# A change to a kernel

A Trainium2 kernel in Tile. Each change is traced through the code before it is run; then its result is given, and at the end why.

## The inputs

From the reference program:

~~~python
kernel_name = 'mk_xattn_ffn_d2_seqx_r4_1a9d7b'
~~~

The reference program's inputs, by name, type and shape:

~~~text
x: float32 [4, 512, 512]
ctx_1024: float32 [4, 512, 256]
L0_xattn_in_proj_w: float32 [512, 256]
L0_xattn_conv_w: float32 [512, 4]
L0_xattn_conv_b: float32 [512]
L0_xattn_x_proj_w: float32 [48, 512]
L0_xattn_dt_proj_w: float32 [512, 16]
L0_xattn_dt_proj_b: float32 [512]
L0_xattn_A_log: float32 [512, 16]
L0_xattn_D: float32 [512]
L0_ffn_gate_weight: float32 [64, 512]
L0_ffn_gate_up_proj: float32 [64, 384, 512]
L0_ffn_down_proj: float32 [64, 512, 192]
L0_ffn_similarity: float32 [64, 64]
L1_xattn_Wq: float32 [512, 2048]
L1_xattn_Wk: float32 [256, 2048]
L1_xattn_Wv: float32 [256, 2048]
L1_xattn_Wo: float32 [2048, 512]
L1_xattn_gq: float32 [128]
L1_xattn_gk: float32 [128]
L1_ffn_w1: float32 [2048, 512]
L1_ffn_w2: float32 [512, 2048]
~~~

## The kernel

This version passes the check below. Parts that the changes do not touch are left out, as marked.

~~~python
from contextlib import ExitStack
import concourse.bass as bass
import concourse.tile as tile
from concourse import mybir
from concourse._compat import with_exitstack
from concourse.masks import make_identity
# ... lines 7 to 12 stand in the diff
AF = mybir.ActivationFunctionType
ALU = mybir.AluOpType
AX = mybir.AxisListType
PSUM = bass.MemoryType.PSUM
DRAM = bass.MemoryType.DRAM
P = 128
B, S, DM = 4, 512, 512
NT = B * S // P
NC = DM // P
# ... lines 22 to 25 left out
E, TOPK, SEL, FI = 64, 8, 4, 192
THRESH = 0.5
FL = FI - P
# ... lines 29 to 36 left out
NOV = (B * S * TOPK - (ROOM[-1] - P + 1)) // P
H, HD = 16, 128
HG = 4
KEYS_LATE = [(b, h) for b in (2, 3) for h in range(8, H)]
DH = 2048
RESET = 1e30
MAGIC = 12582912.0
class Common:
# ... lines 45 to 53 left out
    def gains(self, w):
        nc, pool = self.nc, self.pool
        g = pool.tile([HD, 2], F32, name="gains")
        nc.gpsimd.dma_start(g[:, 0:1], w["gq"])
        nc.gpsimd.dma_start(g[:, 1:2], w["gk"])
        self.gkq = pool.tile([HD, 1], F32, name="gkq")
        nc.gpsimd.tensor_tensor(self.gkq, g[:, 0:1], g[:, 1:2], ALU.mult)
        nc.gpsimd.tensor_scalar(self.gkq, self.gkq, HD ** -0.5, None, ALU.mult)
def rsqrt(nc, pool, out, v, tag):
    shape = list(out.shape)
    r = pool.tile(shape, F32, name=f"rs_r_{tag}", tag=f"rs_r_{tag}")
    t = pool.tile(shape, F32, name=f"rs_t_{tag}", tag=f"rs_t_{tag}")
    nc.scalar.activation(t, v, AF.Sqrt)
    nc.vector.reciprocal(r, t)
    nc.vector.tensor_tensor(t, r, r, ALU.mult)
    nc.vector.tensor_tensor(t, t, v, ALU.mult)
    nc.vector.tensor_scalar(t, t, -0.5, 1.5, ALU.mult, ALU.add)
    nc.vector.tensor_tensor(out, r, t, ALU.mult)
def layernorm_stats(nc, pool, xs, tag):
# ... lines 73 to 75 left out
        st = pool.tile([P, 6], F32, name=f"st_{tag}", tag=f"st_{tag}")
# ... lines 77 to 81 left out
    rsqrt(nc, pool, rstd, ve, tag)
# ... lines 83 to 95 left out
class Stats:
    def __init__(self, cm, x_all, pool, work):
        self.cm, self.x_all, self.work = cm, x_all, work
        self.all = [pool.tile([P, 2, 4], F32, name=f"s_all{i}") for i in range(NT // 2)]
        self.rstd, self.nmr = ([t[:, :, k] for t in self.all] for k in (2, 3))
    def pair(self, i):
# ... lines 102 to 109 left out
        gp.tensor_tensor(rstd, rstd, self.cm.half.to_broadcast([P, 2]), ALU.pow)
        gp.tensor_tensor(nmr, mv[:, :, 0], rstd, ALU.mult)
        gp.tensor_scalar(nmr, nmr, -1.0, None, ALU.mult)
class Gate:
    W = E + SEL
    def __init__(self, cm, x_all, w, dr, const, work, rows, turned, psum, stats):
        self.cm, self.x_all, self.dr, self.stats = cm, x_all, dr, stats
        self.work, self.rows, self.turned, self.psum = work, rows, turned, psum
# ... lines 118 to 123 left out
    def norm(self, t):
        nc = self.nc
        n, i = divmod(t, 2)
        xn = self.s[t] = self.rows.tile([P, DM], F32, name="g_xn")
        nc.scalar.activation(xn, self.x_all[:, t, :], AF.Identity,
                             bias=self.stats.nmr[n][:, i:i + 1],
                             scale=self.stats.rstd[n][:, i:i + 1])
        nc.sync.dma_start(self.dr["xn"][t * P:(t + 1) * P, :], xn)
    def turn(self, t):
        xn = self.s[t]
        pt = self.s[t] = self.turned.tile([P, NC, P], F32, name="g_pt", tag="pt")
        for c in range(NC):
            self.nc.tensor.transpose(pt[:, c, :], xn[:, c * P:(c + 1) * P], self.cm.ident)
    def take(self, t):
        if t % 2 == 0:
            self.s["xT"] = self.work.tile([P, NC, 2, P], F32, name="g_xT")
        self.nc.scalar.copy(self.s["xT"][:, :, t % 2, :], self.s.pop(t))
# ... lines 141 to 146 left out
    def turn_logits(self, t):
        nc = self.nc
        lT = self.work.tile([E, 2, P], F32, name="g_lT")
        nc.scalar.copy(lT, self.s.pop("plT").rearrange("e (a t) -> e a t", a=2))
# ... lines 151 to 153 left out
    def exps(self, t):
        nc, pl = self.nc, self.s.pop("pl")
        nmx = self.work.tile([P, 2], F32, name="g_nmx")
        nc.vector.tensor_reduce(nmx, pl, AX.X, ALU.max, negate=True)
        for a in range(2):
            z = self.s[t - 1 + a] = self.work.tile([P, 3, self.W], F32, name=f"g_z{a}")
            nc.gpsimd.memset(z[:, 0, E:], 2.0)
            nc.gpsimd.memset(z[:, 1, E:], 0.0)
            nc.scalar.activation(z[:, 0, 0:E], pl[:, a, :], AF.Exp, bias=nmx[:, a:a + 1])
# ... lines 163 to 175 left out
def ssm_phase(ctx, cm, x_all, w, kv, router_stats):
    tc, nc = cm.tc, cm.nc
    pool = {n: ctx.enter_context(tc.tile_pool(name=f"a_p{n}", bufs=n)) for n in (1, 2, 3, 4, 5)}
    cp = ctx.enter_context(tc.tile_pool(name="a_const", bufs=1))
    small = ctx.enter_context(tc.tile_pool(name="a_small", bufs=2))
    dp = ctx.enter_context(tc.tile_pool(name="a_dram", bufs=1, space=DRAM))
    ps = ctx.enter_context(tc.tile_pool(name="a_ps", bufs=1, space=PSUM))
    py = ctx.enter_context(tc.tile_pool(name="a_py", bufs=1, space=PSUM))
# ... lines 184 to 191 left out
    st = {}
    def load_ctx(b, again=False):
# ... lines 194 to 198 left out
        st[b] = dict(ctx=t, u=[], gz=[], delta=[], du=[], bb=[], cb=[],
                     mv=small.tile([P, NC, 2], F32, name="mv"))
    winT = cp.tile([P, KC, DM], F32, name="winT")
# ... lines 202 to 213 left out
    for at, rows_ in ((slice(0, DR), slice(0, DR)), (slice(R // 2, R), slice(DR, DR + 2 * DS))):
# ... lines 215 to 264 left out
        nc.scalar.activation(u, pin, AF.Identity, bias=vecs["conv_b"][:, c:c + 1],
                             scale=vecs["conv_w"][:, c, DC - 1:])
# ... lines 267 to 354 left out
    def values(b, n, Wv):
        g, kc = divmod(n, S // P)
        pv = pvs[b, n] = ps.tile([P, HG * HD], F32, name="pv")
        at = slice(kc * P, (kc + 1) * P)
        for k in range(KC):
            nc.tensor.matmul(pv, st[b]["ctx"][:, k, at], Wv[:, k, :], start=k == 0,
                             stop=k == KC - 1)
# ... lines 362 to 375 left out
    def decays(q, early=False):
        if q < len(seq) and q not in dAs:
# ... lines 378 to 380 left out
            for j in range(2):
                n = 2 * i + j
                nc.scalar.activation(dAs[q][:, j, :], st[b]["delta"][c], AF.Exp,
# ... lines 384 to 400 left out
    def sums(q):
# ... lines 402 to 411 left out
    def direct(b, c):
        st[b]["Du"] = pool[1].tile([P, S], F32, name="Du")
        nc.scalar.activation(st[b]["Du"], st[b]["u"][c], AF.Copy, scale=vecs["D"][:, c:c + 1])
# ... lines 415 to 420 left out
    def take_gate(b, c):
        s = st[b]
        s["gzT"] = pool[1].tile([P, NC, P], F32, name="gzT")
        nc.scalar.copy(s["gzT"], s["pgz"])
# ... lines 425 to 429 left out
    def ahead(b, s):
# ... lines 431 to 434 left out
        if s == 20 and b + 1 < B:
            load_ctx(b + 1)
        if s == 20 and b + 1 == B:
# ... lines 438 to 448 left out
    def ahead_ends(b, s):
        if s in (22, 28):
            decays((b - 1) * SL + s + 2, early=True)
        if 0 < s < 21:
            c, j = divmod(s - 1, 5)
# ... lines 454 to 462 left out
    keys = Keys(cm, w, kv, cm.k_small, lambda n: pool[1].tile([P, S], F32, name=f"k_{n}"),
# ... lines 464 to 476 left out
    for b in range(B - 1):
# ... lines 478 to 480 left out
    last_q = (B - 1) * SL
    for h in range(H):
# ... lines 483 to 516 left out
    for q, (b, c, i) in enumerate(seq):
        inputs(q + 2)
        ahead_of = b + 1 < B and q % 2 == 0 and q > 0
# ... lines 520 to 532 left out
        if q % SL == 8 and b + 1 < B:
# ... lines 534 to 543 left out
        if b + 1 < B:
# ... lines 545 to 549 left out
        if q % 2:
            values((b + 1) % B, q % SL // 2, wvs[q // 8])
        elif q > 0 and not ahead_of:
            take_values(*last)
        last = (b + 1) % B, q % SL // 2
        sums(q - 1)
# ... lines 556 to 560 left out
        if b + 1 < B:
# ... lines 562 to 565 left out
    sums(len(seq) - 1)
# ... lines 567 to 571 left out
    result(B - 1, NC - 1)
def bmid(ap, n):
    return ap.unsqueeze(1).to_broadcast([ap.shape[0], n, ap.shape[1]])
@with_exitstack
def moe_phase(ctx, cm, x_all, w, kv, dr, router_stats, out):
    tc, nc = cm.tc, cm.nc
    order = ctx.enter_context(ExitStack())
    order.enter_context(tc.manual_schedule())
    ssm_phase(cm, x_all, w, kv, router_stats)
    keep = ctx.enter_context(tc.tile_pool(name="b_keep", bufs=1))
    dp = ctx.enter_context(tc.tile_pool(name="b_dram", bufs=1, space=DRAM))
    y_dram = dp.tile([ROWS[E], DM], F32, name="y_dram")
# ... lines 584 to 591 stand in the diff
    tern = Ternary(cm, keep, w)
# ... lines 593 to 598 stand in the diff
            route(cm, x_all, w, dr, router_stats, r, more, late, keys, ex)
            ctx_k = ex.run(tern, more, late, keys, kv)
        order.close()
        many = nc.values_load(r["many"][0:1, 0:1], min_val=0, max_val=NOV)
        with tc.If(many > 0):
            rest(cm, x_all, w, dr["xn"], z_dram, r, many)
    with tc.manual_schedule():
        attend(cm, x_all, w, kv, y_dram, r["wk"], r["pos"], tern, late, ctx_k, keys.wk, out)
# ... lines 607 to 612 left out
def combine_slot(cm, pool, x_all, y_dram, wk, pos, t, k):
    nc = cm.nc
    yg = gather(nc, pool, "yg", DM, y_dram[:, :], pos[:, t, k:k + 1])
# ... lines 616 to 618 left out
def route(ctx, cm, x_all, w, dr, router_stats, r, more, late, keys, ex):
    tc, nc = cm.tc, cm.nc
    cp = ctx.enter_context(tc.tile_pool(name="r_const", bufs=1))
# ... lines 622 to 633 left out
    def iota(shape, name, pattern, mult=0, dtype=I32, long=False):
        t = late.tile(shape, dtype, name=name, tag="hq") if long else cp.tile(shape, dtype, name=name)
        gp.iota(t, pattern=pattern, base=0, channel_multiplier=mult)
        return t
    def cast(t, name, dtype=F32):
        f = c[name] = cp.tile(list(t.shape), dtype, name=name)
        act.copy(f, t)
# ... lines 641 to 650 left out
    def made(name, shape, pattern, mult=0, dtype=F32):
        casts.append((iota(shape, f"{name}_i", pattern, mult, long=name == "bias"), name, dtype))
# ... lines 653 to 657 left out
    def lanes():
        c["lanes"] = cp.tile([E, P], F16, name="lanes")
        act.copy(c["lanes"], c["lane"][0:E, :].to_broadcast([E, P]))
    def rows_16():
        c["col"] = iota([P, 3, E, 2], "col", [[1, 3], [16, E], [0, 2]], dtype=I16)
    def lanes_16():
        c["lin"] = iota([P, P, 2], "lin", [[1, P], [0, 2]], dtype=I16)
# ... lines 665 to 668 left out
    left = [(1, h) for h in list(range(H // 2, H)) + list(range(5, H // 2))]
    left += [(b, h) for b in (2, 3) for h in range(5, H // 2)]
    banks = dict(pk="k", kpss="k")
    def load_keys():
        gp.dma_start(k_ctx, w["ctxT"][:, S:2 * S].rearrange("(k p) s -> p k s", p=P))
        keys.load(H // 2, H, late, "hid", gp)
        keys.load(5, H // 2, more, "slot_tmp", gp)
        load_ctx(2, more, "wt")
# ... lines 677 to 681 left out
    def key_row(n):
        if n == "sq":
            return cp.tile([P, S], F32, name="k_sq")
        if not kTs:
            t = late.tile([P, 2, S], F32, name="k_kT", tag="hq")
# ... lines 687 to 697 left out
    m48 = r["m48"] = more.tile([P, NT, 2, E], F16, name="m48")
    mT = late.tile([E, NT, P], F16, name="mT", tag="Th")
# ... lines 700 to 702 left out
    def count(t):
# ... lines 704 to 707 left out
        h, i = divmod(t, HALF)
# ... lines 709 to 711 left out
    def take_mask(h):
        act.copy(mT[:, h * HALF:(h + 1) * HALF, :], c["mT", h])
    def mapping():
        def col(a, name):
# ... lines 716 to 718 left out
            vec.tensor_reduce(s, d, AX.X, ALU.add)
# ... lines 720 to 746 left out
        r["map"] = more.tile([E, E], F32, name="map")
        vec.tensor_copy(r["map"], c["map"])
    chosen = r["chosen"] = more.tile([P, NT, E], F16, name="chosen")
# ... lines 750 to 755 left out
    def add_half():
        with nc.allow_low_precision("whole numbers up to 8"):
            vec.tensor_reduce(half_sum, chosen[:, 0:HALF, :].rearrange("p t e -> p e t"), AX.X, ALU.add)
    def ranks(h):
# ... lines 760 to 762 left out
        pe.matmul(pr.rearrange(f), c["onesb"], c["bias"].rearrange(f), start=True, stop=False,
# ... lines 764 to 772 left out
    codes = r["codes"] = more.tile([P, NT, E], F32, name="codes")
    top = r["top"] = more.tile([P, NT, TOPK], F32, name="slot_codes")
    def code(h):
        at = slice(h * HALF, (h + 1) * HALF)
# ... lines 777 to 780 left out
    col = cp.tile([P, NT, TOPK], I16, name="slot_col")
    lin = cp.tile([P, NT, TOPK], I16, name="slot_lin")
    def decode(h):
        at = slice(h * HALF, (h + 1) * HALF)
        v = p2.tile([P, HALF, TOPK], I32, name="v")
        vec.tensor_scalar(v, top[:, at, :], -1.0, None, ALU.add)
        for out, op, by in ((col, ALU.arith_shift_right, 7), (lin, ALU.bitwise_and, P - 1)):
            t = p2.tile([P, HALF, TOPK], I32, name="v2")
            vec.tensor_scalar(t, v, by, None, op)
            vec.tensor_copy(out[:, at, :], t)
    def onehots(t):
        def equal(name, numbers, made, n):
            pool, tag = (p3, "g_xn") if name == "ol" else (p2, "g_xT")
            o = pool.tile([P, SL // 2, n, 2], F16, name=name, tag=tag)
            k = numbers[:, t, :].rearrange("p (a b) -> p a b", b=2).unsqueeze(2)
            vec.tensor_tensor(o, k.to_broadcast([P, SL // 2, n, 2]),
                              made.unsqueeze(1).to_broadcast([P, SL // 2, n, 2]), ALU.is_equal)
# ... lines 798 to 801 left out
        act.activation(ot, ol, AF.Copy, scale=c["tok"][:, t:t + 1])
# ... lines 803 to 814 left out
    def places():
# ... lines 816 to 821 left out
        ks = cp.tile([E, E], F32, name="keys")
# ... lines 823 to 826 left out
        c["at"] = cp.tile([E, E], F16, name="at")
        vec.tensor_scalar(c["at"], c["e"][0:E, :], place, None, ALU.is_equal)
# ... lines 829 to 833 left out
        vec.tensor_copy(r["widx"], rows)
# ... lines 835 to 845 left out
        vec.tensor_copy(r["tok"], pk)
# ... lines 847 to 943 left out
class Keys:
    KC = CTX // P
    KB = S // P
    def __init__(self, cm, w, kv, small, row, psum, ctx, direct=None):
        self.cm, self.nc, self.w, self.kv = cm, cm.nc, w, kv
        self.small, self.row, self.psum, self.ctx, self.direct = small, row, psum, ctx, direct
# ... lines 950 to 960 left out
        ctx, at = self.ctx(b)
# ... lines 962 to 966 left out
    def evict(self):
# ... lines 968 to 970 left out
        sq, kT = self.row("sq"), self.row("kT")
        self.nc.scalar.activation(sq, pk, AF.Square)
        self.nc.scalar.activation(kT, pk, AF.Copy, scale=self.cm.gkq)
        self.nc.sync.dma_start(self.kv["k"][b, h], kT)
        self.pk, self.sq = None, (b * H + h, sq)
    def squares(self):
        if self.sq is None:
            return
        i, sq = self.sq
# ... lines 980 to 983 left out
        self.sq, self.pss = None, (i, pss)
    def take(self):
# ... lines 986 to 988 left out
        if self.direct is None:
            ms = self.small.tile([P, self.KB], F32, name="k_ms")
        else:
            ms, self.direct = self.direct[:, 0:self.KB], self.direct[:, self.KB:]
        self.nc.scalar.activation(ms, pss, AF.Copy, bias=EPS, scale=1.0 / HD)
# ... lines 994 to 1002 left out
class Expert:
    def __init__(self, cm, wp, sp, yp, ps, pg, po, w, xn_dram):
        self.cm, self.nc = cm, cm.nc
        self.wp, self.sp, self.yp, self.ps, self.pg, self.po = wp, sp, yp, ps, pg, po
# ... lines 1007 to 1055 left out
    def down(self, s, outs):
        nc, n, h, wd, W = self.nc, s["n"], s["h"], s["wd"], DM // 2
        rows = [slice(j * P, j * P + m) for j, m in enumerate(n)]
        halves = slice(0, FL), slice(FL, P)
        narrow = len(n) == 3 and n[2] <= P // 2
        wide = n[:2] if narrow else n
        pos = [self.po.tile([P, DM], F32, name="po") for _ in n]
# ... lines 1063 to 1086 left out
class Experts:
    def __init__(self, cm, w, dr, y_dram, r, wp):
        self.cm, self.w, self.dr, self.y_dram, self.r, self.wp = cm, w, dr, y_dram, r, wp
        self.st = [{} for _ in range(E)]
# ... lines 1091 to 1102 left out
    def run_in(self, ctx, tern, more, late, keys, kv):
        cm, ex, st = self.cm, self.ex, self.st
        tc = cm.tc
        ex.sp = ctx.enter_context(tc.tile_pool(name="e_s", bufs=2))
        ex.yp = ctx.enter_context(tc.tile_pool(name="e_y", bufs=3))
        ex.ps = ctx.enter_context(tc.tile_pool(name="e_ps", bufs=2, space=PSUM))
        ex.pg = ctx.enter_context(tc.tile_pool(name="e_pg", bufs=3, space=PSUM))
        ex.po = ctx.enter_context(tc.tile_pool(name="e_po", bufs=3, space=PSUM))
        tp = ctx.enter_context(tc.tile_pool(name="e_t", bufs=2))
        ctx_k = late_contexts(keys, self.w, late)
        slots, norms = slot_tasks(cm, self.dr, kv, self.r, more, ex.ps)
# ... lines 1114 to 1116 left out
        held = []
# ... lines 1118 to 1147 left out
def slot_tasks(cm, dr, kv, r, pool, ps):
# ... lines 1149 to 1152 left out
    wt = r["weights"] = pool.tile([P, NT, E], F32, name="wt", tag="wt")
# ... lines 1154 to 1196 left out
    def weigh(n):
        if n == 0:
            vec.tensor_tensor(wt, wt, r["m48"][:, :, 0, :], ALU.mult)
        elif n == 1:
# ... lines 1201 to 1203 left out
            vec.reciprocal(s, s)
            vec.tensor_tensor(wt, wt, s.unsqueeze(2).to_broadcast([P, NT, E]), ALU.mult)
    def remap(q):
        at = slice(q * NC, (q + 1) * NC)
# ... lines 1208 to 1211 left out
        act.copy(wT, pt)
        def left():
# ... lines 1214 to 1216 left out
            act.copy(wt[:, at, :], pw)
# ... lines 1218 to 1230 left out
    def weight(k, n):
        if n == 0:
            vec.tensor_tensor(tmp, codes, top[:, :, k:k + 1].to_broadcast([P, NT, E]),
# ... lines 1234 to 1236 left out
        else:
            vec.tensor_reduce(r["wk"][:, :, k:k + 1], tmp, AX.X, ALU.add)
# ... lines 1239 to 1244 left out
    KB = S // P
    late = {b * H + h for b, h in KEYS_LATE}
    cols = []
    for k in range(B * H + 1):
        if k < B * H and k not in late:
            if not cols or cols[-1][1] < k * KB:
                cols.append([k * KB, k * KB])
            cols[-1][1] += KB
    n = sum(c1 - c0 for c0, c1 in cols)
    def key_norms(step):
        if step == 0:
            c["rk"] = pool.tile([P, n], F32, name="krk")
            at = 0
            for c0, c1 in cols:
                nc.sync.dma_start(c["rk"][:, at:at + c1 - c0], kv["ms"][:, c0:c1])
                at += c1 - c0
        elif step == 1:
            rsqrt(nc, pool, c["rk"], c["rk"], "k")
            return lambda: None
        else:
# ... lines 1265 to 1268 left out
            act.copy(rows[0:a1 - a0, :], pt[0:a1 - a0, :])
            at = 0
            for c0, c1 in cols:
                lo, hi = max(at, a0), min(at + c1 - c0, a1)
                if lo < hi:
                    nc.sync.dma_start(kv["r"][c0 + lo - at:c0 + hi - at, :],
# ... lines 1275 to 1283 left out
def rest(ctx, cm, x_all, w, xn_dram, z_dram, r, many):
    tc, nc = cm.tc, cm.nc
    vec, gp = nc.vector, nc.gpsimd
    cp = ctx.enter_context(tc.tile_pool(name="o_const", bufs=1))
    p2 = ctx.enter_context(tc.tile_pool(name="o_p2", bufs=2))
    shape = [P, NT, TOPK]
    def iota(shape, name, pattern, mult=0, dtype=F32):
        t = cp.tile(shape, I32, name=f"o_{name}_i")
# ... lines 1292 to 1299 left out
    tokf = iota([P, NT], "tok", [[P, NT]], mult=1)
    lane = iota([P, 1], "lane", [[0, 1]], mult=1)
    tok = cp.tile([P, NOV], I32, name="o_tok")
    widx = cp.tile([P, NOV], I32, name="o_widx")
    with tc.tile_pool(name="o_ps", bufs=1, space=PSUM) as ps:
# ... lines 1305 to 1327 left out
        v = cp.tile(shape, I32, name="o_v")
        vec.tensor_scalar(v, r["top"], -1.0, None, ALU.add)
        ei, ri = (cp.tile(shape, I32, name=f"o_{n}i") for n in "er")
# ... lines 1331 to 1336 left out
        for k in range(TOPK):
            oh = p2.tile([P, NT, E], F32, name="o_oh")
            vec.tensor_tensor(oh, ef[:, :, k:k + 1].to_broadcast([P, NT, E]), bmid(iota_e, NT),
                              ALU.is_equal)
            for out, what in ((row, bmid(shifts, NT)), (over, bmid(rooms, NT)),
                              (wo, r["weights"])):
                sel = p2.tile([P, NT, E], F32, name="o_sel")
                vec.tensor_tensor(sel, oh, what, ALU.mult)
                vec.tensor_reduce(out[:, :, k:k + 1], sel, AX.X, ALU.add)
# ... lines 1346 to 1355 left out
        pos = cp.tile(shape, I32, name="o_pos")
        vec.tensor_copy(pos, rowz)
        rowi = cp.tile(shape, I32, name="o_rowi")
        vec.tensor_copy(rowi, row)
        parts = []
        for name, op, by in (("blk", ALU.arith_shift_right, 7), ("lin", ALU.bitwise_and, P - 1)):
            ti = cp.tile(shape, I32, name=f"o_{name}_i")
# ... lines 1363 to 1376 left out
        vec.tensor_copy(tok, ptok)
# ... lines 1378 to 1384 left out
        vec.tensor_copy(widx, rows)
    zero = cp.tile([P, DM], F32, name="o_zero")
# ... lines 1387 to 1393 left out
    with tc.For_i(0, many, 1) as i:
        at = wp.tile([P, 2], I32, name="o_at")
        vec.tensor_copy(at[:, 0:1], tok[:, bass.ds(i, 1)])
        vec.tensor_copy(at[:, 1:2], widx[:, bass.ds(i, 1)])
        s = ex.load(at[:, 1:2], [at[:, 0:1]])
        ex.turn_x(s, 0)
        for m in range(3):
            ex.gate_up(s, m)
        ex.down(s, [z_dram[bass.ds(i * P, P), :]])
    combine(cm, x_all, z_dram, wo, pos)
# ... lines 1404 to 1410 stand in the diff
        self.ws = [keep.tile([P, 1], F32, name=f"ws{n}") for n in (1, 2)]
    def tasks(self, pool, ps):
        cm, nc = self.cm, self.cm.nc
        L = NC * DH // (2 * NC)
        def load(n, c):
            t = pool.tile([P, L], F32, name="wf")
            if n == 0:
                nc.sync.dma_start(t, self.w["w1T"][c // 2 * P:(c // 2 + 1) * P,
                                                   c % 2 * L:(c % 2 + 1) * L])
            else:
                k = L // DM
# ... lines 1422 to 1430 left out
        def add(n, c):
            nc.vector.tensor_reduce(self.part[n][:, c:c + 1], ready.pop(0), AX.X, ALU.add,
                                    apply_absolute_value=True)
            fetch()
        def mean(n):
            one = pool.tile([P, 1], F32, name="wone")
            nc.vector.tensor_reduce(one, self.part[n], AX.X, ALU.add)
            def left():
                pm = ps.tile([P, 1], F32, name="pm", tag="pt")
                nc.tensor.matmul(pm, cm.ones, one, start=True, stop=True)
                nc.vector.tensor_scalar(self.mean[n], pm, 1.0 / (DM * DH), EPS, ALU.mult, ALU.max)
                nc.vector.reciprocal(self.ws[n], self.mean[n])
            return left
        def round_(n, c):
# ... lines 1445 to 1451 stand in the diff
        for n in range(2):
            calls += [(add, n, c) for c in range(2 * NC)] + [(mean, n)]
            calls += [(round_, n, c) for c in range(2 * NC)]
        return [lambda f=f, a=a: f(*a) for f, *a in calls]
def quantize(nc, out, t, scale):
    nc.vector.tensor_scalar(t, t, scale, MAGIC, ALU.mult, ALU.add)
    nc.gpsimd.tensor_scalar(out, t, -MAGIC, 1.0, ALU.add, ALU.mult)
@with_exitstack
def attend(ctx, cm, x_all, w, kv, y_dram, wk, pos, tern, late, ctx_k, wk_k, out):
    tc, nc = cm.tc, cm.nc
    pool = {n: ctx.enter_context(tc.tile_pool(name=f"c_p{n}", bufs=n)) for n in (1, 2, 3, 4, 7)}
    small = ctx.enter_context(tc.tile_pool(name="c_small", bufs=3))
    pmm = ctx.enter_context(tc.tile_pool(name="c_pmm", bufs=3, space=PSUM))
    psc = ctx.enter_context(tc.tile_pool(name="c_psc", bufs=2, space=PSUM))
    ptr = ctx.enter_context(tc.tile_pool(name="c_ptr", bufs=2, space=PSUM))
    pav = ctx.enter_context(tc.tile_pool(name="c_pav", bufs=1, space=PSUM))
    W4 = HG * HD
    KB = S // P
    NG4 = H // HG
    half = pool[1].tile([P, HG], F32, name="half")
    nc.vector.memset(half, -0.5)
    groups = [(b, g) for b in range(B) for g in range(NG4)]
    heads = [(b, g, h) for b, g in groups for h in range(HG)]
    xnTs, st = {}, {}
    ks, vs, eTs, oTs, es = {}, {}, {}, {}, {}
    rows = [(t, k) for t in range(NT) for k in range(TOPK)]
    ygs = []
    def fetch(n, into=None):
        for _ in range(n):
            t, k = rows.pop(0)
            yg = pool[4].tile([P, DM], F32, name="yg") if into is None else into
# ... lines 1483 to 1491 left out
    def stats(t, name):
        sts = small.tile([P, 6], F32, name=f"st_{name}")
        nc.vector.bn_stats(sts, x_all[:, t, :])
        mv = small.tile([P, 2], F32, name=f"mv_{name}")
        nc.vector.bn_aggr(mv, sts)
        ve = small.tile([P, 1], F32, name=f"ve_{name}")
        nc.gpsimd.tensor_scalar(ve, mv[:, 1:2], EPS, None, ALU.add)
        rstd = small.tile([P, 1], F32, name=f"rstd_{name}")
        nc.gpsimd.tensor_tensor(rstd, ve, half[:, 0:1], ALU.pow)
        st[name, t] = mv, rstd
    def normed(t, name):
        mv, rstd = st.pop((name, t))
        xn = st[name, t] = pool[1].tile([P, DM], F32, name=f"xn_{name}")
        nc.vector.tensor_scalar(xn, x_all[:, t, :], mv[:, 0:1], rstd, ALU.subtract, ALU.mult)
        return xn
    def turn_x(t):
# ... lines 1508 to 1512 left out
        nc.scalar.copy(xnTs[t], pt)
# ... lines 1514 to 1520 left out
    def load_o(b, g):
        s = st[b, g]
        s["Wo"] = pool[2].tile([P, HG, DM], F32, name="Wo")
        nc.sync.dma_start(s["Wo"], w["Wo"][g * W4:(g + 1) * W4, :].rearrange("(h p) e -> p h e",
                                                                             p=P))
    def load_kv(n):
        if n < len(heads):
            b, g, h = heads[n]
            kT = pool[3].tile([HD, S], F32, name="kT")
            nc.sync.dma_start(kT, kv["k"][b, g * HG + h])
            rk = pool[2].tile([HD, S], F32, name="rk")
            first = (b * H + g * HG + h) * KB
            r = kv["r"][first:first + KB, :].rearrange("n p -> (n p)")
            nc.sync.dma_start(rk, r.unsqueeze(0).to_broadcast([HD, S]))
            vs[n] = pool[4].tile([P, KB, HD], F32, name="v")
            nc.sync.dma_start(vs[n], kv["v"][b, g, :, :, h * HD:(h + 1) * HD])
            ks[n] = kT, rk
    def norm_k(n, by=nc.gpsimd):
        if n < len(heads):
            kT, rk = ks[n]
            by.tensor_tensor(kT, kT, rk, ALU.mult)
            ks[n] = kT
    def queries(b, g, i):
        s = st[b, g]
        pq = pmm.tile([P, HG, HD], F32, name="pq", tag="pmm")
# ... lines 1546 to 1548 left out
        sq = pool[1].tile([P, HG, HD], F32, name="sq")
        nc.scalar.activation(sq, pq, AF.Square)
        s["q"] = pq, sq
    def norm_q(b, g):
        pq, sq = st[b, g]["q"]
        ms = small.tile([P, HG], F32, name="qms")
        nc.vector.tensor_reduce(ms, sq, AX.X, ALU.add)
        rq = small.tile([P, HG], F32, name="rq")
        nc.gpsimd.tensor_scalar(ms, ms, 1.0 / HD, EPS, ALU.mult, ALU.add)
        nc.gpsimd.tensor_tensor(rq, ms, half, ALU.pow)
        st[b, g]["q"] = pq, rq
    def scale_q(b, g):
        pq, rq = st[b, g]["q"]
        qn = st[b, g]["q"] = pool[1].tile([P, HG, HD], F32, name="qn")
        nc.vector.tensor_tensor(qn, pq, rq.unsqueeze(2).to_broadcast([P, HG, HD]), ALU.mult)
    def turn_q(b, g, i):
        s = st[b, g]
        if i == 0:
            s["qT"] = pool[2].tile([HD, HG, S], F32, name="qT")
# ... lines 1568 to 1570 left out
            nc.tensor.transpose(pt[:, h, :], qn[:, h, :], cm.ident)
        nc.scalar.copy(s["qT"][:, :, i * P:(i + 1) * P], pt)
    def scores(n, i):
        b, g, h = heads[n]
        pscore = psc.tile([P, S], F32, name="psc")
        nc.tensor.matmul(pscore, st[b, g]["qT"][:, h, i * P:(i + 1) * P], ks[n],
# ... lines 1577 to 1593 stand in the diff
            nc.tensor.transpose(pt[:, kc, :], e[:, kc * P:(kc + 1) * P], cm.ident)
        nc.scalar.copy(eTs[n][:, :, i * P:(i + 1) * P], pt)
    def values(n):
        po = pav.tile([HD, S], F32, name="po")
        eT, v = eTs.pop(n), vs.pop(n)
# ... lines 1599 to 1605 stand in the diff
        for h in range(HG):
            nc.tensor.matmul(px, oTs[j * HG + h][:, i * P:(i + 1) * P], st[b, g]["Wo"][:, h, :],
                             start=h == 0, stop=h == HG - 1)
        st["px", i] = px
    def take_projected(j, i):
        xv = x_all[:, groups[j][0] * NC + i, :]
        nc.vector.tensor_tensor(xv, xv, st.pop(("px", i)), ALU.add)
    NH = DH // P
# ... lines 1614 to 1616 left out
    ff = {}
    def scales(mx, wm, name):
        nc.vector.tensor_scalar(mx, mx, EPS, None, ALU.max)
        sc = small.tile([P, 1], F32, name=f"sc{name}")
        nc.vector.reciprocal(sc, mx)
        nc.vector.tensor_scalar(sc, sc, 127.0, None, ALU.mult)
        de = small.tile([P, 1], F32, name=f"de{name}")
        nc.vector.tensor_scalar(de, mx, 1.0 / 127.0, wm, ALU.mult, ALU.mult)
        return sc, de
    def turn_b(qT, q, n, name, by_dma):
        if by_dma:
            nc.sync.dma_start_transpose(qT, q)
# ... lines 1629 to 1632 left out
        nc.scalar.copy(qT, pt)
    def ffn_x(t):
        xn = normed(t, "d")
        mx = small.tile([P, 1], F32, name="mxa")
        nc.vector.tensor_reduce(mx, xn, AX.X, ALU.max, apply_absolute_value=True)
        ff[t] = scales(mx, tern.mean[0], "a")
    def ffn_xq(t):
        sc, de = ff.pop(t)
        xq = pool[1].tile([P, DM], BF16, name="xq")
        quantize(nc, xq, st.pop(("d", t)), sc)
        ff[t] = de, xq
    def ffn_xT(t):
        de, xq = ff.pop(t)
        xT = pool[1].tile([P, NC, P], BF16, name="Tx")
        turn_b(xT, xq, NC, "x", t < NT - NC)
        ff[t] = de, xT
    def ffn_up(t, half):
# ... lines 1650 to 1656 stand in the diff
        de, xT = ff["up", t]
        hid = ff[t][0]
        for n in range(2 * half, 2 * half + 2):
            ph = pmm.tile([P, CH], F32, name="ph", tag="pmm")
            for c in range(NC):
                nc.tensor.matmul(ph, xT[:, c, :], w1[:, c, n * CH:(n + 1) * CH],
                                 start=c == 0, stop=c == NC - 1)
            nc.scalar.activation(hid[:, n * CH:(n + 1) * CH], ph, AF.Gelu, scale=de)
    def ffn_max(t, n):
        hid, hmx = ff[t]
        nc.vector.tensor_reduce(hmx[:, n:n + 1], hid[:, n * CH:(n + 1) * CH], AX.X, ALU.max,
                                apply_absolute_value=True)
    def ffn_h(t):
        hid, hmx = ff.pop(t)
        mx = small.tile([P, 1], F32, name="mxb")
        nc.vector.tensor_reduce(mx, hmx, AX.X, ALU.max)
        turn = t >= NT - NC and t % 2
        hq = (pool[2] if turn else late).tile([P, DH], BF16, name="hq", tag="qT" if turn else "hq")
        ff[t] = hid, hq, *scales(mx, tern.mean[1], "b")
    def ffn_hq(t, n):
        hid, hq, sc, de = ff[t]
        at = slice(n * CH, (n + 1) * CH)
        quantize(nc, hq[:, at], hid[:, at], sc)
    def ffn_hT(t, n):
        hid, hq, sc, de = ff[t]
        if n == 0:
            ff["hT"] = late.tile([P, NH, P], BF16, name="Th")
        turn_b(ff["hT"][:, n * 8:(n + 1) * 8, :], hq[:, n * 8 * P:(n + 1) * 8 * P], 8, "h",
               t < NT - NC)
    def ffn_down(t, half):
        if half == 0:
            ff["po", t] = pmm.tile([P, DM], F32, name="pf", tag="pmm")
        po, hT = ff["po", t], ff["hT"]
        for c in range(half * NH // 2, (half + 1) * NH // 2):
            nc.tensor.matmul(po, hT[:, c, :], w2[:, c, :], start=c == 0, stop=c == NH - 1)
    def ffn_y(t):
        *_, de = ff.pop(t)
        po = ff.pop(("po", t))
        y = ff[t] = pool[1].tile([P, DM], F32, name="y", tag="sq" if t >= NT - NC else "xn_d")
        nc.vector.scalar_tensor_tensor(y, po, de, x_all[:, t, :], ALU.mult, ALU.add)
    def store(t):
        nc.sync.dma_start(out[t * P:(t + 1) * P, :], ff.pop(t))
    front, back = {}, {}
    def put(where, u, f, *a):
        where.setdefault(u, []).append((f, *a))
    last = len(groups) - 1
    for n, (b, g, h) in enumerate(heads):
        j = n // HG
        u = n * KB
        if j < last and j > 0:
            after = groups[j + 1]
            put(front, u + 1, queries, *after, h)
            put(back, u + 2, norm_q, *after)
            put(back, u + 3, scale_q, *after)
            put(front, u + 4, turn_q, *after, h)
        if j > 0:
            put(front, u + 4, project, j - 1, h)
            put(back, u + 5, take_projected, j - 1, h)
        if h == 0:
            put(back, u, load_q, j + 2)
            put(back, u + 1, load_o, b, g)
        put(back, u + 3, load_kv, n + 3)
        put(back, u + 3, norm_k, n + 2)
        at = n % H
        if b + 1 < B:
            for k in range(3):
                if 0 <= 3 * (at - 2) + k < NC * TOPK:
                    put(back, u + k, add, 1)
            if 0 <= 3 * (at - 1) < NC * TOPK:
                put(back, u + 2, fetch, min(3, NC * TOPK - 3 * (at - 1)))
            if at >= 11 and at < 15:
                t = (b + 1) * NC + at - 11
                put(back, u + 1, stats, t, "c")
                put(back, u + 3, normed, t, "c")
                put(front, u + 4, turn_x, t)
        if b > 0 and h == 1:
            t = (b - 1) * NC + g
            put(back, u + 2, stats, t, "d")
            put(back, u + 4, ffn_x, t)
            put(back, u + 5, ffn_xq, t)
            put(front, u + 6, ffn_xT, t)
            put(front, u + 7, ffn_up, t, 0)
            put(front, u + 11, ffn_up, t, 1)
            for k, at in enumerate((8, 9, 12, 12)):
                put(back, u + at, ffn_max, t, k)
            put(back, u + 12, ffn_h, t)
            for k in range(4):
                put(back, u + 13 + k // 2, ffn_hq, t, k)
            put(front, u + 14, ffn_hT, t, 0)
            put(front, u + 15, ffn_hT, t, 1)
            put(front, u + 15, ffn_down, t, 0)
            put(front, u + 19, ffn_down, t, 1)
            put(back, u + 20, ffn_y, t)
            put(back, u + 21, store, t)
    def do(where, u):
        for f, *a in where.pop(u, []):
            f(*a)
    n_ms = len(KEYS_LATE) * KB
    ms = pool[1].tile([P, n_ms], F32, name="k_ms")
    def key_row(n):
        return pool[7].tile([P, S], F32, name=f"k_{n}", tag="oT")
    def key_bank(shape, name):
        if name == "kpss":
            return pav.tile(shape, F32, name=name, tag="po")
        return psc.tile(shape, F32, name=name, tag="psc")
    keys = Keys(cm, w, kv, small, key_row, key_bank,
                lambda b: (ctx_k[b], 0), direct=ms)
    keys.wk = wk_k
    first = KEYS_LATE[0][1]
    steps = []
    def later(time, f, *a):
# ... lines 1768 to 1774 stand in the diff
        at = n % 16 - KB
        if n >= 16 and 0 <= at < KB:
            at = -1
        later(START + n * GAP, fetch, 1, places[at] if at >= 0 else None)
        later(START + n * GAP + FLIGHT, add, 1)
    left = list(KEYS_LATE)
# ... lines 1781 to 1791 left out
    for i in range(H // 2):
        later(2.6 * i, some_keys)
    later(FRONT + 0.4, key_ends)
    for i in range(NC):
# ... lines 1796 to 1798 left out
        at = FRONT + i * WINDOW
# ... lines 1800 to 1809 left out
        later(at + 12.1, scores, 0, i)
# ... lines 1811 to 1813 left out
        if i < KB - 1:
            later(at + 14.7, weights, 0, i)
        if i < KB - 2:
            later(at + 15, turn, 0, i)
    for f, n, time in ((load_q, 0, 9.5), (load_kv, 0, 14.5), (load_q, 1, 17.5), (load_kv, 1, 44),
                       (load_kv, 2, 50)):
        later(time, f, n)
# ... lines 1821 to 1827 stand in the diff
        rows = pool[1].tile([n_ms, P], F32, name="k_rows", tag="xn_d")
        nc.scalar.copy(rows, pr)
        for b in (2, 3):
            at = (b * H + first) * KB
            nc.sync.dma_start(kv["r"][at:at + n_ms // 2, :],
                              rows[(b - 2) * n_ms // 2:(b - 1) * n_ms // 2, :])
    for *_, f, a in sorted(steps, key=lambda x: x[:2]):
        f(*a)
    assert not left
    load_q(2)
    load_o(0, 0)
    load_kv(3)
    put(back, KB * 3 + 4, last_norms)
    put(back, KB * 5 + 4, last_keys)
# ... lines 1842 to 1857 stand in the diff
        do(back, u)
    assert not front
    t0 = (B - 1) * NC
    def first(i):
        take_projected(last, i)
        stats(t0 + i, "d")
    for i in range(2):
        project(last, i, psc, "psc")
# ... lines 1866 to 1870 left out
    for i in range(NC + 1):
# ... lines 1872 to 1878 left out
        if i + 2 < NC:
            project(last, i + 2, psc, "psc")
# ... lines 1881 to 1893 left out
        if i > 0:
            ffn_y(t - 1)
            store(t - 1)
# ... lines 1897 to 1899 left out
def whole(ctx, tc, io):
    nc = tc.nc
    keep = ctx.enter_context(tc.tile_pool(name="keep", bufs=1))
    x_all = keep.tile([P, NT, DM], F32, name="x_all")
    cm = Common(tc, keep)
    dp = ctx.enter_context(tc.tile_pool(name="kv", bufs=1, space=DRAM))
# ... lines 1906 to 1912 stand in the diff
    stats = Stats(cm, x_all, keep, cm.k_small)
    moe_phase(cm, x_all, io, kv, dr, stats, io["out"])
def kernel(**inputs):
    import numpy as np
    import concourse.bacc as bacc
    from concourse.bass_utils import run_bass_kernel_spmd
# ... lines 1919 to 1925 left out
    arrays = {
        "x": get("x").reshape(B * S, DM),
        "ctxT": get("ctx_1024").reshape(B * S, CTX).T,
# ... lines 1929 to 1934 left out
        "dt_proj_b": get(a + "dt_proj_b").reshape(1, DM),
# ... lines 1936 to 1941 left out
        .reshape(E * P, 2 * DM),
# ... lines 1943 to 1947 left out
        "gq": get(c + "gq").reshape(HD, 1),
        "gk": get(c + "gk").reshape(HD, 1),
# ... lines 1950 to 1956 left out
    io["out"] = nc.dram_tensor("out", (B * S, DM), F32, kind="ExternalOutput").ap()
# ... lines 1958 to 1960 left out
    return r.results[0]["out"].reshape(B, S, DM)
~~~

## The check

Each version is built for the chip and then run in the instruction-level simulator with its race detector on. The run must end, and the outputs must be finite and agree with the reference within bounds. A version can fail by a data race, a semaphore race, a deadlock, NaN or inf, wrong values, a read of memory that it has not written, or a refusal by the build. The simulator fills memory that was never written with NaN and refuses most reads of bytes that still belong to an earlier tile. Tile gives a tile its slot at its first write; tiles of one tag take their slots in the order in which the code first writes them, while other ready work may be reordered; a deadlock over slots is found when the kernel is built.

## Change 1, to the kernel above

~~~diff
--- before.py
+++ after.py
@@ -7,6 +7,7 @@
 F32 = mybir.dt.float32
 F16 = mybir.dt.float16
 BF16 = mybir.dt.bfloat16
+F8 = mybir.dt.float8e4
 I16 = mybir.dt.int16
 I32 = mybir.dt.int32
 U32 = mybir.dt.uint32
@@ -584,8 +585,6 @@
     z_dram = dp.tile([NOV * P, DM], F32, name="z_dram")
     r = dict(wk=keep.tile([P, NT, TOPK], F32, name="wk"),
              pos=keep.tile([P, NT, TOPK], I32, name="pos"),
-             tok=keep.tile([P, 3, E], I32, name="tok"),
-             widx=keep.tile([P, E], I32, name="widx"),
              nov=keep.tile([E, 1], F32, name="nov"),
              room=keep.tile([E, 1], F32, name="room"),
              many=keep.tile([1, 1], I32, name="many"))
@@ -593,6 +592,8 @@
     late = ctx.enter_context(tc.tile_pool(name="b_late", bufs=1))
     with ExitStack() as es:
         more = es.enter_context(tc.tile_pool(name="b_more", bufs=1))
+        r["tok"] = more.tile([P, 3, E], I32, name="tok")
+        r["widx"] = more.tile([P, E], I32, name="widx")
         keys = Keys(cm, w, kv, cm.k_small, None, None, None)
         with tc.tile_pool(name="e_w", bufs=4) as wp:
             ex = Experts(cm, w, dr, y_dram, r, wp)
@@ -1404,7 +1405,7 @@
 class Ternary:
     def __init__(self, cm, keep, w):
         self.cm, self.w = cm, w
-        self.out = [keep.tile([P, NC * DH], BF16, name=f"w{n}") for n in (1, 2)]
+        self.out = [keep.tile([P, NC * DH], F8, name=f"w{n}") for n in (1, 2)]
         self.mean = [keep.tile([P, 1], F32, name=f"wmean{n}") for n in (1, 2)]
         self.identb = keep.tile([P, P], BF16, name="identb")
         self.part = [keep.tile([P, 2 * NC], F32, name=f"part{n}") for n in (1, 2)]
@@ -1445,7 +1446,8 @@
             t = ready.pop(0)
             nc.vector.tensor_scalar(t, t, self.ws[n], 1.0, ALU.mult, ALU.min)
             nc.vector.tensor_scalar(t, t, -1.0, MAGIC, ALU.max, ALU.add)
-            nc.scalar.activation(self.out[n][:, c * L:(c + 1) * L], t, AF.Copy, bias=-MAGIC)
+            nc.scalar.activation(self.out[n][:, c * L:(c + 1) * L], t, AF.Copy, bias=-MAGIC,
+                                 saturate=False)
             fetch()
         nc.vector.tensor_copy(self.identb, cm.ident)
         calls = [(fetch,), (fetch,)]
@@ -1577,17 +1579,54 @@
                          start=True, stop=True)
         mx = small.tile([P, 1], F32, name="mx")
         nc.vector.tensor_reduce(mx, pscore, AX.X, ALU.max, negate=True)
-        e = pool[3].tile([P, S], F32, name="e")
+        e = pool[2].tile([P, S], F32, name="e")
         tot = small.tile([P, 1], F32, name="tot")
         nc.scalar.activation(e, pscore, AF.Exp, bias=mx, accum_out=tot)
         es[n, i] = e, tot
+    def by_pe(n):
+        return n == 0 or n == len(heads) - 1
+    sums, planes, turned, rows_r = {}, {}, {}, {}
+    def exps(n, i):
+        b, g, h = heads[n]
+        if i == 0:
+            sums[n] = small.tile([P, KB], F32, name="sums")
+        pscore = psc.tile([P, S], F32, name="psc")
+        nc.tensor.matmul(pscore, st[b, g]["qT"][:, h, i * P:(i + 1) * P], ks[n],
+                         start=True, stop=True)
+        mx = small.tile([P, 1], F32, name="mx")
+        nc.vector.tensor_reduce(mx, pscore, AX.X, ALU.max, negate=True)
+        e = pool[2].tile([P, S], F32, name="e")
+        nc.scalar.activation(e, pscore, AF.Exp, bias=mx, accum_out=sums[n][:, i:i + 1])
+        halves = e[:, :].bitcast(I16).rearrange("p (s two) -> p two s", two=2)
+        t = planes[n, i] = pool[2].tile([P, 2, S], I16, name="planes")
+        nc.scalar.copy(t[:, 1], halves[:, 1])
+        nc.gpsimd.tensor_copy(t[:, 0], halves[:, 0])
+    def turn_planes(n, i):
+        t = planes.pop((n, i))
+        out = turned[n, i] = pool[3].tile([P, 2 * KB, P], I16, name="turned")
+        nc.sync.dma_start_transpose(out, t.rearrange("p two s -> p (two s)"))
+    def join(n, i):
+        if i == 0:
+            eTs[n] = pool[2].tile([P, KB, S], F32, name="eT")
+        t = turned.pop((n, i))
+        out = eTs[n][:, :, :].bitcast(I16).rearrange("p k (s two) -> p two k s", two=2)
+        at = slice(i * P, (i + 1) * P)
+        nc.vector.tensor_copy(out[:, 1, :, at], t[:, KB:])
+        nc.scalar.copy(out[:, 0, :, at], t[:, 0:KB])
+    def store_sums(n):
+        t = sums.pop(n)
+        nc.vector.reciprocal(t, t)
+        nc.sync.dma_start(kv["sums"][n].rearrange("(i p) -> p i", p=P), t)
+    def load_sums(n):
+        r = rows_r[n] = pool[1].tile([HD, S], F32, name="r_sums")
+        nc.sync.dma_start(r, kv["sums"][n].unsqueeze(0).to_broadcast([HD, S]))
     def weights(n, i):
         e, tot = es[n, i]
         nc.vector.reciprocal(tot, tot)
         nc.vector.tensor_scalar(e, e, tot, None, ALU.mult)
     def turn(n, i):
         if i == 0:
-            eTs[n] = pool[1].tile([P, KB, S], F32, name="eT")
+            eTs[n] = pool[2].tile([P, KB, S], F32, name="eT")
         e, _ = es.pop((n, i))
         pt = ptr.tile([P, KB, P], F32, name="pet", tag="pt")
         for kc in range(KB):
@@ -1599,7 +1638,10 @@
         for kc in range(KB):
             nc.tensor.matmul(po, v[:, kc, :], eT[:, kc, :], start=kc == 0, stop=kc == KB - 1)
         oTs[n] = pool[7].tile([HD, S], F32, name="oT")
-        nc.scalar.copy(oTs[n], po)
+        if n in rows_r:
+            nc.vector.tensor_tensor(oTs[n], po, rows_r.pop(n), ALU.mult)
+        else:
+            nc.scalar.copy(oTs[n], po)
     def project(j, i, pool=pmm, tag="pmm"):
         b, g = groups[j]
         px = pool.tile([P, DM], F32, name="px", tag=tag)
@@ -1650,7 +1692,7 @@
         if half == 0:
             de, xT = ff.pop(t)
             turn = t >= NT - NC and t % 2
-            hid = (pool[1] if turn else late).tile([P, DH], F32, name="hid",
+            hid = (pool[2] if turn else late).tile([P, DH], F32, name="hid",
                                                    tag="eT" if turn else "hid")
             ff[t] = hid, small.tile([P, DH // CH], F32, name="hmx")
             ff["up", t] = de, xT
@@ -1768,7 +1810,7 @@
         steps.append((time, len(steps), f, a))
     START, GAP, FLIGHT = 3.0, 1.35, 6.0
     FRONT, WINDOW = 21.0, 14.5
-    wide = [pool[1].tile([P, KB, S], F32, name="yg_first", tag="eT")]
+    wide = [pool[2].tile([P, KB, S], F32, name="yg_first", tag="eT")]
     wide += [pool[2].tile([P, HG, DM], F32, name="yg_more", tag="Wo") for _ in range(2)]
     places = [t[:, k] for t in wide for k in range(KB)]
     for n in range(NC * TOPK):
@@ -1821,7 +1863,7 @@
     for n in range(3):
         later(FRONT + (0, 2.5, 3.2)[n] * WINDOW + 9, norm_k, n, nc.vector)
     def last_norms():
-        rsqrt(nc, small, ms, ms, "late")
+        rsqrt(nc, pool[1], ms, ms, "late")
     def last_keys():
         pr = ptr.tile([n_ms, P], F32, name="pkr", tag="pt")
         nc.tensor.transpose(pr, ms, cm.ident)
@@ -1842,16 +1884,26 @@
     for u in range(KB, len(heads) * KB + 2):
         n, i = divmod(u, KB)
         if n < len(heads):
-            scores(n, i)
-        if i == 2:
+            (scores if by_pe(n) else exps)(n, i)
+            if not by_pe(n):
+                turn_planes(n, i)
+        m, k = divmod(u - 2, KB)
+        if i == 2 and by_pe(n - 1):
             values(n - 1)
-        turn(*divmod(u - 2, KB))
+        if i == 3 and not by_pe(n - 1):
+            values(n - 1)
+        (turn if by_pe(m) else join)(m, k)
         do(front, u)
-        if n < len(heads):
-            weights(*divmod(u - 1, KB))
+        if i == 1 and not by_pe(n - 1):
+            load_sums(n - 1)
+        m, k = divmod(u - 1, KB)
+        if n < len(heads) and by_pe(m):
+            weights(m, k)
         do(back, u)
+        if i == 0 and not by_pe(n - 1):
+            store_sums(n - 1)
         if u == len(heads) * KB:
-            weights(*divmod(u - 1, KB))
+            weights(m, k)
     values(len(heads) - 1)
     for u in range(u + 1, u + 10):
         do(front, u)
@@ -1906,7 +1958,8 @@
     kv = dict(v=dp.tile([B, H // HG, P, S // P, HG * HD], F32, name="v_dram"),
               k=dp.tile([B, H, HD, S], F32, name="k_dram"),
               ms=dp.tile([P, B * H * (S // P)], F32, name="ms_dram"),
-              r=dp.tile([B * H * (S // P), P], F32, name="r_dram"))
+              r=dp.tile([B * H * (S // P), P], F32, name="r_dram"),
+              sums=dp.tile([B * H, S], F32, name="sums_dram"))
     dr = dict(xn=dp.tile([B * S, DM], F32, name="xn_dram"),
               z=dp.tile([NT, P, 3, Gate.W], F32, name="z_dram"))
     cm.k_small = ctx.enter_context(tc.tile_pool(name="k_small", bufs=2))
~~~

### Trace

1. Hunks in order.
- `F8` is added.
- `tok` (768 B/partition) and `widx` (256 B) move from `keep` to `more`.
- `Ternary.out` goes from BF16 to F8, and its writer gets `saturate=False`.
- `e` goes from 3 slots to 2, and `eT` from 1 to 2, with `hid` and `yg_first` on the same tag.
- New functions are `by_pe`, `exps`, `turn_planes`, `join`, `store_sums` and `load_sums`. New tags are `planes` (2), `turned` (3), `sums` (3) and `r_sums` (1).
- `values` may multiply by `r_sums`. The late `rsqrt` temporaries move to `pool[1]`.
- The main loop is rescheduled. `kv["sums"]` [64, 512] is added in DRAM.

2. `tok` and `widx`: `more` lives inside `with ExitStack() as es`. `route`, `ex.run` and `rest` all sit in that block, and `rest` builds its own `o_tok` and `o_widx`. `attend`, outside it, takes only `r["wk"]` and `r["pos"]`. `r["tok"]` is set before `route` runs `vec.tensor_copy(r["tok"], pk)`. The lifetime covers every printed use.

3. F8 weights: t is clipped to [-1, 1], MAGIC is added and `bias=-MAGIC` removes it, so the values are -1, 0 and 1, exact in an 8-bit float. `ffn_up` then multiplies BF16 `xT` by F8 `w1`. Is a mixed pair legal? The Trainium skill does not say. Neither operand is fp32, and no printed line refuses it. The views `w1` and `w2` are left out. This stays a small residual risk.

4. Space in `attend`, per partition. Added: `eT` +8192, `planes` 2×2048 = 4096, `turned` 3×2048 = 6144, `r_sums` 2048, which makes 20480; `sums` adds 3×32 padded = 96. Removed: `e` 2048, `Ternary.out` 2×8192 = 16384, `tok` and `widx` 1024, and the `rs_*` temporaries going from 3×2×256 to 2×256, which is 1024. That makes 20480. Net growth is about 96 B. The full total cannot be formed from the printed lines.

5. Plane split: `e` as I16 is [P, 1024], rearranged to [P, 2, 512], with index 0 the low half. ScalarE copies the high plane and GpSimd the low one, both in SBUF. Integers of 16 bits pass through fp32 exactly, so no bit is lost. Both halves of `t` are written before the DMA reads it.

6. Transpose: the input is [128, 1024] and the output [128, 8, 128], 2-byte. That is the shape `ffn_hT` already sends through `turn_b`. The Trainium skill's DMA page asks for a 2-byte dtype, partitions in multiples of 16, an SBUF destination and issue from SP or ACT; all hold. It also warns that two transposing streams corrupt each other. The printed transposes, `turn_planes` and `turn_b`, are both on `nc.sync`, so there is one stream.

7. `join`: block index = two·4 + kc, so `t[:, KB:]` is the high plane. The target `out[:, 1, :, at]` is [P, 4, 128], matching the source. Four joins fill all 512 columns in both halves. The two engines write disjoint bytes.

8. First trips. u=4: `exps(1,0)`, `turn_planes(1,0)`, `turn(0,2)`, `weights(0,3)`. u=5: `exps(1,1)`, `turn(0,3)`. u=6: `values(0)`, then `join(1,0)`. Head 0 had `weights` for i=0..2 and `turn` for i=0,1 in the steps, so none is missing.

9. Can two `e` slots hang? At u=4, e(0,2) and e(0,3) are live, and `exps(1,0)` writes a third before `turn(0,2)` in the code. The exp on ScalarE waits for the transposes of e(0,2) on TensorE. Those follow only the score matmul of (1,0), need the already issued `weights(0,2)`, and write a `pt` slot whose earlier readers precede this exp. They need nothing from the waiting exp, so there is no cycle. At u=5 the exp waits for the slot of e(1,0), read only by the plane copies of u=4, or for that of e(0,3), whichever is free first; the latter needs `turn(0,3)` and so `weights(0,3)` from VectorE at u=4. That work may need ScalarE work of u=4, which is ahead of the waiting exp. Again there is no cycle.

10. The same at the end. u=254: exp(63,2) waits for `turn(63,0)`. u=255: exp(63,3) waits for `turn(63,1)`, and TensorE reaches that after `values(62)`. `values(62)` needs joins finished at u=253 and the `po` slot that `values(61)` left at u=251. Both are earlier, so the wait ends. Only a builder that refuses any slot request placed ahead of its release in code order would reject this; the stated rule lets other ready work proceed.

11. Middle trip, head n: exps run at 4n..4n+3 and joins at 4n+2..4n+5. `store_sums` comes at 4n+4 after all four `accum_out` columns, `load_sums` at 4n+5, and `values` at 4n+7. `turned` has three live and three slots. `eT(n+1)` starts at 4n+6 while `eT(n)` lives to 4n+7: two slots. `r_sums` is read at 4n+7 and rewritten at 4n+9.

12. Moving `values` later: `v` has four slots, and `values(n-1)` at 4n+3 still precedes `load_kv(n+3)` in `do(back, 4n+3)`. `project(j-1,0)` is at 16j+4, after `values(4j-1)` at 16j+3. For `oT`, at 16j+15 there are four old and three new: seven slots. The next write is at 16j+19, after `project(j-1,3)` at 16j+16.

13. Sums in DRAM: `"(i p) -> p i"` puts query i·128+p at column i, row p, and the broadcast row indexes queries as `po` [HD, S] does. The reciprocal comes before the store. Tile tracks the DRAM tile, so the load waits for the store's completion. Multiplying `po` takes one PSUM and one SBUF input on VectorE, which is legal. Head 63 has no `rows_r`, uses `weights`, and its (63,3) is weighted at u=256 and turned at u=257.

14. Tail: `hid` for t=13 and 15 takes the `eT` slots after heads 62 and 63; its 8192 B fit. `ms` is [P, 64], and the `rsqrt` temporaries have own tags.

15. Weighing: no certain fault was found. The riskiest new access is the third `e` at u=4 and u=254, closed by `turn` transposes that depend on nothing after the waiting exp. Next come the mixed BF16×F8 matmul and the space total. The forecast is that it should pass.

Verdict before the run: it passes the check (chance of passing: 77 in 100).

### Result

The version deadlocked.

~~~text
DeadlockException: Deadlock detected!
Tile xn_d_15496 (needed by I-15497, InstTensorScalarPtr from kernel.py::1507) is waiting for a slot of tag 'xn_d' (without tag= or offset=, a tile's tag is its name) of pool 'c_p1' (bufs=1); all of that tag's slots are held by y_15494.
Tile psc_15571 (needed by I-15572, InstMatmult from kernel.py::1594) is waiting for a slot of tag 'psc' (without tag= or offset=, a tile's tag is its name) of pool 'c_psc' (bufs=2); all of that tag's slots are held by psc_15509, psc_15537.
If the tiles on a line above must be live at the same time, raise bufs= for their tag or give some of them another tag.
  line 2011, in kernel: with tile.TileContext(nc) as tc:
~~~

## Trying a fix

The message says `xn_d_15496`, written in `normed` on VectorE, waits for the one slot held by `y_15494`; `psc_15571` waits behind `psc_15509` and `psc_15537`. With u the unit of head h == 1, `ffn_y(t)` and the next token tile's `ffn_x` both run in `do(back, u + 20)`, but `store(t)` is put at u + 21. The change's `turn_planes` at u + 21 puts a DMA on `nc.sync` ahead of that store. It waits for `planes`, hence for `exps` and its `mx` reduction, queued on VectorE behind the blocked `normed`. That closes the cycle; the `psc` line follows from it. A repair must issue the store before `ffn_x`. Moving it to u + 20 does so and needs no extra slot.

~~~diff
--- before.py
+++ after.py
@@ -1790,5 +1790,5 @@
             put(front, u + 19, ffn_down, t, 1)
             put(back, u + 20, ffn_y, t)
-            put(back, u + 21, store, t)
+            put(back, u + 20, store, t)
     def do(where, u):
         for f, *a in where.pop(u, []):
~~~

At u + 20 the list now holds `ffn_y(t)`, `store(t)`, then the `ffn_x` put four heads later, so the `y` slot depends only on earlier work. No tile or byte is added; the last store moves from unit 265 to 264, still inside the loop. The recounts of `turned`, `planes`, `eT`, `r_sums` and `pmm` show no second cycle. What remains is a hidden fault in values, space or the mixed BF16 by F8 matmul, so a pass is likely. Chance of passing: 77 in 100.

The patched version passed the check.

The run confirms the order: with `store` directly behind `ffn_y`, the check passes, the BF16 by F8 matmul and the space included. The patch cures the fault with one line and gives up no part of the change. `y` still shares the one `xn_d` slot, so `normed` still waits for that store to finish. The printed tail already pairs `ffn_y(t - 1)` with `store(t - 1)`. The sentence that a repair must issue the store before `ffn_x` is too strict: the message also offers a second slot, which would cost SBUF, or another tag. The patched version was not run on a chip.

## Why change 1 failed

`attend` runs under `tc.manual_schedule()`, so each engine keeps code order. A write that needs a slot must not wait for a release queued behind work that itself needs something the waiting engine does only after that write. The rule comes from the code and the message. The slot overlap also stands in the passing kernel. There no DMA stood on the sync queue ahead of the store that needed VectorE work placed behind `normed`. The change puts more than `turn_planes` there: `store_sums` at the end of u + 20 has its reciprocal behind `normed` on VectorE and its DMA first in the queue, and `load_sums` at u + 21 waits for that DMA. Either `store_sums` or `turn_planes` alone would close the cycle, and the moved store stands ahead of both.

On a chip. The build stops while the instructions are being ordered, so no program exists and nothing reaches a chip.

The trace in hindsight. Step 11 went wrong by omission. It counted slots only for tiles that the diff adds or resizes, and no step walked the FFN entries `put(back, u + 20, ffn_y, t)`, `put(back, u + 21, store, t)` and `put(back, u + 4, ffn_x, t)` against the new DMAs. Step 6 visited `nc.sync` but asked only whether transposes share one stream, not what now waits in front of older DMAs. It was assumed that one-slot tags untouched by the diff stay safe.

The printed tag choice `"xn_d"` for `y`, the 16-step spacing of `h == 1` heads and the order of `turn_planes` before `do(back, u)` were enough to find it. Step 9 used the right method, but on `e` alone. Its conclusion and that of step 10 hold, since the patched version keeps that order and passes. Step 15 therefore ranked the wrong risks on top, the third `e`, the mixed matmul and space, and its forecast of a pass was wrong. The byte sums of step 4 and the slot counts of steps 11 and 12 recount correctly.

To carry over. When a change puts a DMA that waits on compute into an in-order queue, list every older DMA behind it that frees a slot. Then check whether the compute it waits on is queued behind a writer wanting that slot, especially for one-slot tags shared across steps.
